# A change to a kernel

A Trainium2 kernel in raw Bass. Each change is traced through the code before it is run; then its result is given, and at the end why.

## The inputs

From the reference program:

~~~python
kernel_name = 'mk_adaln_d1_jaxref_r4_22f9aa'
~~~

The reference program's inputs, by name, type and shape:

~~~text
L0_attn_x: float32 [2, 1024, 512]
L0_attn_Wq: float32 [512, 512]
L0_attn_Wk: float32 [32, 512]
L0_attn_Wv: float32 [32, 512]
L0_attn_Wo: float32 [512, 512]
L0_attn_w_pre: float32 [512]
L0_attn_w_qn: float32 [32]
L0_attn_w_kn: float32 [32]
L0_ffn_router_weight: float32 [64, 512]
L0_ffn_e_bias: float32 [64]
L0_ffn_w_gate: float32 [64, 512, 176]
L0_ffn_w_up: float32 [64, 512, 176]
L0_ffn_w_down: float32 [64, 176, 512]
L0_ffn_sh_gate: float32 [512, 176]
L0_ffn_sh_up: float32 [512, 176]
L0_ffn_sh_down: float32 [176, 512]
L0_c: float32 [2, 512]
L0_wmod: float32 [512, 3072]
~~~

## The kernel

This version passes the check below. Parts that the changes do not touch are left out, as marked.

~~~python
import concourse.bass as bass
from concourse import mybir
from contextlib import ExitStack
B, S, D = 2, 1024, 512
H, HD = 16, 32
P = 128
NTOK = B * S
TPB = S // P
NT = NTOK // P
CH = 512
TPC = CH // P
QC = S // CH
KC = D // P
GH = 4
NG = H // GH
E, EI, TOPK, GROUPS, TOPG = 64, 176, 8, 8, 4
CAP = 2 * 1024 * TOPK // E
HALVES = CAP // P
NSLOT = E * CAP
ROUTED_SCALE = 2.5
LN_EPS, RMS_EPS = 1e-5, 1e-6
# ... lines 22 to 25 left out
UNITS_B = sum(NG * 2 * TPC * (qc + 1) for qc in range(QC))
PVS_B = UNITS_B // 2
# ... lines 28 to 34 left out
def build_program(nc, x, c_t, wmod, wq_t, wkv_t, wo_t, w_pre, w_qn, w_kn, router_t, e_bias,
                  gate_up, w_down, sh_gate_up, sh_down, consts, masks, tokids, slot_init, out):
    f32, f32r, bf16, i32 = mybir.dt.float32, mybir.dt.float32r, mybir.dt.bfloat16, mybir.dt.int32
    ALU, ACT, AX = mybir.AluOpType, mybir.ActivationFunctionType, mybir.AxisListType
# ... lines 39 to 44 stand in the diff
        def sem(name):
            return ctx.enter_context(nc.semaphore(name))
        def sb(where, name, shape, dt=f32):
# ... lines 48 to 57 stand in the diff
        upper_b = sb(ctx, "upper_b", [P, P], bf16)
        ones_b = sb(ctx, "ones_b", [P, P], bf16)
        ones = sb(ctx, "ones", [P, HD])
        mhalf = sb(ctx, "mhalf", [P, NT + 1])
# ... lines 62 to 69 left out
        att = ExitStack()
        kpad = sb(att, "kpad", [P, GH, S], f32r)
        qs = sb(att, "qs", [P, 2, H, P])
        wq = sb(att, "wq", [P, KC, D])
# ... lines 74 to 76 left out
        qh = sb(att, "qh", [P, H, HD])
        qpT = sb(att, "qpT", [P, NG, P], f32r)
        qk = sb(att, "qk", [P, H + 1, HD])
        t1 = sb(att, "t1", [P, H + 1, HD])
        t2 = sb(att, "t2", [P, H + 1, HD])
        qr = sb(att, "qr", [P, H + 1, HD])
        xn = sb(att, "xn", [P, 2, D])
        hT = sb(att, "hT", [P, 2, KC, P])
# ... lines 85 to 93 stand in the diff
        wpre = sb(pre, "wpre", [P, KC])
        silu_c = sb(pre, "silu_c", [P, KC, B])
        st = sb(pre, "st", [P, NT, 6])
        pre.close()
# ... lines 98 to 129 left out
        qT = sb(att, "qT", [P, H, CH], f32r)
        probs = sb(att, "probs", [P, 2, GH, CH])
        h2 = sb(att, "h2", [P, 2, D])
        h2T = sb(att, "h2T", [P, 2, KC, P])
        kT = sb(att, "kT", [P, S], f32r)
        v_sb = sb(att, "v_sb", [P, TPB, HD])
        oT = sb(att, "oT", [P, QC, NG, CH])
        osq = sb(att, "osq", [P, CH])
        scratch = sb(att, "scratch", [P, CH])
        st2 = sb(att, "st2", [P, 2, 6])
        mv2 = sb(att, "mv2", [P, 2, 2])
        ve2 = sb(att, "ve2", [P, 2])
        rstd2 = sb(att, "rstd2", [P, 2])
        oms = sb(att, "oms", [P, TPC])
        orstd = sb(att, "orstd", [P, QC, TPC])
# ... lines 145 to 151 stand in the diff
        pay = sb(att, "pay", [P, TPB], i32)
        att.close()
        moe = ExitStack()
# ... lines 155 to 181 left out
        fin_acc = sb(fin, "fin_acc", [P, NT // TPC, TPC, D])
        fin.close()
        ps = ctx.enter_context(nc.psum_tensor("ps", [P, 8, 512], f32))
# ... lines 185 to 190 stand in the diff
        erow = con[:, C_EROW:C_TRI]
        tri = con[:, C_TRI:C_TRASH].rearrange("p (a b) -> p a b", b=GROUPS)
        trash = con[:, C_TRASH:NCONST].rearrange("p (t j) -> p t j", j=TOPK)
        s_mod_in = sem("s_mod_in")
        s_rows_in = [sem(f"s_rows_in{k}") for k in range(2)]
        s_small = sem("s_small")
        s_x = sem("s_x")
        s_slot_init = sem("s_slot_init")
        s_init = sem("s_init")
        s_weights = sem("s_weights")
        s_h2_out = [sem(f"s_h2_out{p}") for p in range(2)]
        s_wts, s_wts_out = sem("s_wts"), sem("s_wts_out")
        s_slot = sem("s_slot")
        s_slots_in = sem("s_slots_in")
        s_sh_w = sem("s_sh_w")
        s_wu = [sem(f"s_wu{p}") for p in range(2)]
        s_wd = [sem(f"s_wd{p}") for p in range(2)]
        s_xg = [sem(f"s_xg{p}") for p in range(2)]
        s_eg = [sem(f"s_eg{p}") for p in range(2)]
# ... lines 210 to 217 stand in the diff
             "max", "nmax", "st", "qT"))
        s_sc, s_exp, s_mask, s_pv, s_on, s_sq = (sem("s_" + n) for n in ("sc", "exp", "mask", "pv", "on", "sq"))
        (s_oss, s_oms, s_orstd, s_at, s_atd, s_var2, s_rstd2, s_h2, s_h2t, s_h2T, s_lg, s_ex, s_sel, s_pos,
         s_pay) = (sem("s_" + n) for n in (
             "oss", "oms", "orstd", "at", "atd", "var2", "rstd2", "h2", "h2t", "h2T", "lg", "ex", "sel", "pos",
             "pay"))
        s_T, s_xa, s_xd, s_gu, s_act, s_hidden, s_hh, s_hid, s_dn, s_ya, s_yd = (sem("s_e" + n) for n in (
            "T", "xa", "xd", "gu", "act", "hidden", "hh", "hid", "dn", "ya", "yd"))
        s_guh, s_gul, s_dh, s_dl, s_dp, s_shh, s_shl = (sem("s_" + n) for n in (
            "guh", "gul", "dh", "dl", "dp", "shh", "shl"))
        s_from, s_to, s_fin = sem("s_from"), sem("s_to"), sem("s_fin")
        s_ot = sem("s_ot")
        s_yfree = sem("s_yfree")
        s_step = sem("s_step")
        def hold(eng, semaphore, value):
            eng.wait_ge(semaphore, value)
            eng.sem_inc(s_step, 1)
        def xtile(t):
# ... lines 236 to 241 stand in the diff
        SLOTTED = 16 * TPB * TOPK
        block = ctx.enter_context(nc.Block())
        @block.sync
        def _(sp):
            sp.dma_start(ct_s[:, :, :], c_t).then_inc(s_mod_in, 16)
            wv = wmod.rearrange("(c p) n -> p c n", p=P)
            xv = x.rearrange("(t p) n -> p t n", p=P)
            sp.dma_start(wmod_s[:, :, 0:2 * D], wv[:, :, 0:2 * D]).then_inc(s_mod_in, 16)
            for c in range(4):
                sp.dma_start(xres[:, 4 * c:4 * c + 4, :], xv[:, 4 * c:4 * c + 4, :]).then_inc(s_x, 16)
            for k in range(2):
# ... lines 253 to 258 stand in the diff
                         zeros[:, 0:D + E].unsqueeze(1).to_broadcast([P, EXTRA // P, D + E])).then_inc(s_init, 16)
            sp.dma_start(acc_dram.rearrange("(t p) n -> p t n", p=P),
                         zeros[:, 0:D].unsqueeze(1).to_broadcast([P, (NTOK + EXTRA) // P, D])).then_inc(s_init, 16)
            with sp.Fori(0, B) as b:
                with sp.Fori(0, TPC) as ii:
                    t = b * TPB + ii
                    sp.wait_ge(s_h2, t + 1)
                    sp.dma_start(h2_dram[ds(t * P, P), 0:D], h2[:, 0, :]).then_inc(s_h2_out[0], 16)
                for ii in range(TPC):
                    t = b * TPB + (TPC + ii)
                    sp.wait_ge(s_h2, t + 1)
                    sp.dma_start(h2_dram[ds(t * P, P), 0:D], h2[:, ii % 2, :]).then_inc(s_h2_out[ii % 2], 16)
                sp.wait_ge(s_wts, b + 1)
                sp.dma_start(h2_dram[ds(b * S, S), D:D + E].rearrange("(t p) e -> p t e", p=P), wts[:, :, :])\
                  .then_inc(s_wts_out, 16)
            sp.wait_ge(s_lg, NT)
            sp.dma_start(sh_gu[:, :, :], sh_gate_up).then_inc(s_sh_w, 16)
# ... lines 276 to 297 left out
            with sp.Fori(0, E // 2 - 1) as i:
                for p in range(2):
# ... lines 300 to 302 left out
                    sp.wait_ge(s_dl, e + 1)
                    sp.wait_ge(s_dp, e + 1)
                    load_down(e + 2, p)
            sp.wait_ge(s_added, 16 * HALVES * E)
            av = acc_dram[0:NTOK, :].rearrange("(t p) n -> p t n", p=P)
            for c in range(NT // TPC):
                sp.dma_start(fin_acc[:, c, :, :], av[:, TPC * c:TPC * c + TPC, :]).then_inc(s_fin_in[c], 16)
            sp.wait_ge(s_out, 16 * (NT // TPC))
        @block.gpsimd
        def _(pool):
            def inv_sqrt(dst, src, n):
                return pool.tensor_tensor(dst, src, mhalf[:, 0:n], ALU.pow)
            def fill_slots(ii):
                for j in range(TOPK):
                    pool.indirect_dma_start(
                        out=slot_dram, out_offset=bass.IndirectOffsetOnAxis(ap=idx8[:, ii, j:j + 1], axis=0),
                        in_=pay[:, ii:ii + 1], in_offset=None).then_inc(s_slot, 16)
# ... lines 320 to 325 stand in the diff
                inv_sqrt(rr[:, :], ms[:, :], H + 1).then_inc(s_rr, 1)
# ... lines 327 to 366 stand in the diff
            pool.wait_ge(s_pay, B + 1)
            for i in range(TPB):
                fill_slots(i)
            pool.wait_ge(s_slot, SLOTTED * (B + 1))
# ... lines 371 to 373 left out
            pool.wait_ge(s_wts_out, 16 * B)
            pool.wait_ge(s_init, 32)
            def gather(e, q):
                hold(pool, s_xd, e + (NSH - 1))
                pool.tensor_copy(from_ix[q][:, :], slots[:, ds(e * HALVES, HALVES)]).then_inc(s_from, 1)
# ... lines 379 to 415 left out
        def _(act):
# ... lines 417 to 422 left out
            act.dma_start(wkn_s[:, :], w_kn.unsqueeze(0).to_broadcast([P, HD])).then_inc(s_small, 16)
            act.dma_start(wq[:, :, :], wq_t).then_inc(s_weights, 16)
# ... lines 425 to 428 left out
            act.activation(silu_c[:, :, :], ct_s[:, :, :], ACT.Silu).then_inc(s_silu, 1)
            def modulate(b, i):
# ... lines 431 to 433 left out
                for cc in range(KC):
                    last = act.activation(hT[:, i % 2, cc, :], ps[:, 6, cc * P:(cc + 1) * P], ACT.Identity,
                                          bias=mcol[:, 0, cc, ds(b, 1)], scale=mcol[:, 1, cc, ds(b, 1)])
                last.then_inc(s_hT, 1)
            def project(b, i):
                t = b * TPB + i
# ... lines 440 to 452 stand in the diff
                    last = act.activation(kpad[r, j, i * P:i * P + P], ps[r, 7, P:2 * P], ACT.Copy)
                last.then_inc(s_packT, 1)
            def stack(b, i):
                ii = i % TPC
# ... lines 457 to 479 stand in the diff
                act.wait_ge(s_h2t, t + 1)
                act.activation(h2T[:, slot, :, :], ps[:, bank, :].rearrange("p (c t) -> p c t", t=P), ACT.Copy)\
                   .then_inc(s_h2T, 1)
            with act.Fori(0, B) as b:
                hold(act, s_wts_out, b * 16)
                modulate(b, 0)
                modulate(b, 1)
                project(b, 0)
# ... lines 488 to 501 stand in the diff
                hold(act, s_lg, (b + 1) * TPB)
                act.activation(ex[:, :, :], ps[:, 7, :].rearrange("p (t e) -> p t e", e=E), ACT.Exp,
                               scale=-1.0).then_inc(s_ex, 1)
            flat = "p a n -> p (a n)"
            def rows_hi(n, p):
                hold(act, s_gu, n + 1)
                act.wait_ge(s_T, n + 3)
                act.activation(x_hi[p][:, :, :].rearrange(flat), pair(0).rearrange(flat), ACT.Copy).then_inc(s_xa, 1)
# ... lines 510 to 540 left out
            def step(n, p):
# ... lines 542 to 574 left out
        def _(pe):
            pe.wait_ge(s_silu, 1)
            for m in range(2):
                for cc in range(KC):
                    for k in range(KC):
                        col = (m * KC + cc) * B
# ... lines 581 to 598 stand in the diff
            pe.sem_inc(s_pv, 2)
            def turn_x(b, i):
                t = b * TPB + i
                pe.wait_ge(s_hT, t)
# ... lines 603 to 606 left out
            def project(b, i, step):
                t = b * TPB + i
                cc = step % KC
# ... lines 610 to 616 stand in the diff
                    if step == 2 * KC - 1:
                        last.then_inc(s_q, 1)
            def pack(b, i):
# ... lines 620 to 704 stand in the diff
                for g in range(NG):
                    last = pe.matmul(ps[:, bank, :], rows_t[:, g, :], wo[:, g, :], start=(g == 0), stop=(g == NG - 1))
                last.then_inc(s_at, 1)
            def turn(t, bank, slot):
# ... lines 709 to 726 left out
            def count(b):
                pe.wait_ge(s_sel, b + 1)
                for i in range(TPB):
                    dst = ps[:, 7, i * E:(i + 1) * E]
# ... lines 731 to 735 left out
            with pe.Fori(0, B) as b:
                turn_x(b, 0)
                turn_x(b, 1)
                pe.wait_ge(s_pay, b + 1)
                for step in range(2 * KC):
                    project(b, 0, step)
                turn_x(b, 2)
                pe.wait_ge(s_qk, b * TPB + 1)
# ... lines 744 to 758 stand in the diff
            pe.sem_inc(s_T, 2)
            pe.sem_inc(s_gu, 2)
            pe.sem_inc(s_dn, 2)
# ... lines 762 to 770 left out
            def up(n, p, w_hi, w_lo):
# ... lines 772 to 777 left out
                def products(to, k):
                    dst, col, wide = to
# ... lines 780 to 838 left out
        def _(dve):
# ... lines 840 to 849 left out
            dve.tensor_copy(bias_b[:, :], mask_s[:, 0:P])
            dve.tensor_copy(upper_b[:, :], mask_s[:, P:2 * P])
            dve.drain()
            dve.memset(ks[:, 3 * HD:3 * HD + 2], 1.0)
# ... lines 854 to 863 stand in the diff
            dve.tensor_scalar(mcol[:, 1, :, :], cols[:, 1, :, :], 1.0, None, ALU.add).then_inc(s_modv, 1)
            dve.wait_ge(s_x, 64)
            for t in range(NT):
                dve.bn_stats(st[:, t, :], xres[:, t, :])
            dve.memset(pay[:, :], 0)
            dve.tensor_scalar(idx8[:, :, :], trash, -1.0, None, ALU.add).then_inc(s_pay, 1)
            dve.drain()
            for t in range(NT):
# ... lines 872 to 901 stand in the diff
                t = b * TPB + i
                dve.tensor_scalar(xn[:, i % 2, :], xtile(t), mv[:, ds(t, 1), 0], rstd[:, ds(t, 1)],
                                  ALU.subtract, ALU.mult).then_inc(s_xn, 1)
            def rotate(b, i):
                t = b * TPB + i
                half = HD // 2
                shape = [P, H + 1, half]
                dve.drain()
                dve.wait_ge(s_qk, t + 1)
# ... lines 911 to 913 left out
                dve.tensor_tensor(t2[:, :, half:HD], qk[:, :, 0:half],
                                  sin[:, i, half:HD].unsqueeze(1).to_broadcast(shape), ALU.mult).then_inc(s_rope, 1)
# ... lines 916 to 923 left out
            def split(b, i):
                t = b * TPB + i
                q_parts = qs[:, i % 2, :, :]
# ... lines 927 to 934 left out
                dve.wait_ge(s_pack, t)
# ... lines 936 to 942 left out
                dve.tensor_tensor(ks[:, HD:2 * HD].bitcast(f32r), t1[:, H, :], ks[:, 0:HD], ALU.subtract)\
                   .then_inc(s_parts, 1)
            def row_max(b, i):
                t = b * TPB + i
# ... lines 947 to 988 stand in the diff
                                         ALU.mult, ALU.mult).then_inc(s_atd, 1)
                dve.drain()
                xt = xtile(t)
                dve.tensor_tensor(xt, xt, scratch[:, :], ALU.add)
                dve.drain()
                dve.bn_stats(st2[:, slot, :], xt)
                dve.drain()
                dve.bn_aggr(mv2[:, slot, :], st2[:, slot, :])
                dve.drain()
                dve.tensor_scalar(ve2[:, slot:slot + 1], mv2[:, slot, 1:2], LN_EPS, None, ALU.add).then_inc(s_var2, 1)
            def shift(b, qc, ii, slot):
                t = b * TPB + (ii + qc * TPC)
                row = h2[:, slot, :]
                dve.wait_ge(s_rstd2, t + 1)
                dve.wait_ge(s_init, 32)
                dve.wait_ge(s_h2_out[slot], (b * STORED[slot] + (ii if qc == 0 else TPC * (1 - slot) + ii // 2)) * 16)
                dve.wait_ge(s_h2t, b * TPB + (ii if qc == 0 else TPC + max(ii - 1, 0)))
                dve.tensor_scalar(row, xtile(t), mv2[:, slot, 0:1], rstd2[:, slot:slot + 1], ALU.subtract, ALU.mult)
                dve.drain()
                dve.tensor_tensor(row, row, rows(b, cscale), ALU.mult)
                dve.drain()
                dve.tensor_tensor(row, row, rows(b, sbias), ALU.add).then_inc(s_h2, 1)
            def route(b):
# ... lines 1012 to 1095 left out
                dve.scalar_tensor_tensor(idx8[:, :, :], key8[:, :, :], -1.0, miss8[:, :, :], ALU.add, ALU.add)\
                   .then_inc(s_pay, 1)
            dve.wait_ge(s_rstd, 1)
            with dve.Fori(0, B) as b:
                normalise(b, 0)
                normalise(b, 1)
                rotate(b, 0)
                normalise(b, 2)
                for i in range(TPB):
# ... lines 1105 to 1114 stand in the diff
                        residual(b, 1, ii + 1, OUT_BANKS[ii + 1], (ii + 1) % 2)
                    shift(b, 1, ii, ii % 2)
                route(b)
# ... lines 1118 to 1121 left out
            dve.sem_inc(s_hidden, 2)
            flat = "p a n -> p (a n)"
# ... lines 1124 to 1126 left out
            def rows_lo(n, p):
                dve.wait_ge(s_xa, n + 1)
                lo_part(x_lo[p], pair(0), x_hi[p]).then_inc(s_xd, 1)
# ... lines 1130 to 1152 left out
            def step(n, p, expert=None):
# ... lines 1154 to 1212 left out
def shape_constants(np):
# ... lines 1214 to 1230 left out
    slot = (NTOK + (np.arange(E * HALVES) % HALVES)[None, :] * P + p[:, None]).astype(np.int32)
    return con, masks, tokid, slot
def kernel(**inputs):
# ... lines 1234 to 1238 left out
    con, masks, tokid, slot = shape_constants(np)
# ... lines 1240 to 1269 left out
~~~

## The check

Each version is built for the chip and then run in the instruction-level simulator with its race detector on. The run must end, and the outputs must be finite and agree with the reference within bounds. A version can fail by a data race, a semaphore race, a deadlock, NaN or inf, wrong values, a read of memory that it has not written, or a refusal by the build. The simulator fills memory that was never written with NaN and refuses most reads of bytes that still belong to an earlier tile.

## Change 1, to the kernel above

~~~diff
--- before.py
+++ after.py
@@ -39,6 +39,7 @@
     ds = bass.ds
     h2_dram = nc.dram_tensor("h2_dram", [NTOK + EXTRA, D + E], f32).ap()
     acc_dram = nc.dram_tensor("acc_dram", [NTOK + EXTRA, D], f32).ap()
+    rows_dram = nc.dram_tensor("rows_dram", [B, 4 * D], f32).ap()
     slot_dram = nc.dram_tensor("slot_dram", [NSLOT + TPB * TOPK * P, 1], i32).ap()
     ctx = ExitStack()
     with ctx:
@@ -48,10 +49,7 @@
             return where.enter_context(nc.sbuf_tensor(name, shape, dt))
         xres = sb(ctx, "xres", [P, NT, D])
         con = sb(ctx, "con", [P, NCONST])
-        ga = sb(ctx, "ga", [P, B, D])
-        sbias = sb(ctx, "sbias", [P, B, D])
-        cscale = sb(ctx, "cscale", [P, B, D])
-        gb = sb(ctx, "gb", [P, B, D])
+        mods = sb(ctx, "mods", [P, 4, B, D])
         mcol = sb(ctx, "mcol", [P, 2, KC, B])
         ident_b = sb(ctx, "ident_b", [P, P], bf16)
         bias_b = sb(ctx, "bias_b", [P, P], bf16)
@@ -85,9 +83,9 @@
         pre = ExitStack()
         wmod_s = sb(pre, "wmod_s", [P, KC, 6 * D])
         ct_s = sb(pre, "ct_s", [P, KC, B])
-        csb = sb(pre, "csb", [P, KC, B, P])
-        gate_t = sb(pre, "gate_t", [P, D])
-        gate_a = sb(pre, "gate_a", [P, D])
+        gate_t = sb(pre, "gate_t", [B, D])
+        gate_a = sb(pre, "gate_a", [B, D])
+        mod_rows = sb(pre, "mod_rows", [B, 4, D])
         mask_s = sb(pre, "mask_s", [P, 2 * P])
         wqn_s = sb(pre, "wqn_s", [P, HD])
         wkn_s = sb(pre, "wkn_s", [P, HD])
@@ -145,7 +143,7 @@
         ssq = sb(att, "ssq", [P, H + 1])
         ms = sb(att, "ms", [P, H + 1])
         rr = sb(att, "rr", [P, H + 1])
-        nmax = sb(att, "nmax", [P, H])
+        nmax = sb(att, "nmax", [P, 2, H])
         seen = sb(att, "seen", [P, E])
         seen_b = sb(att, "seen_b", [P, E], bf16)
         idx8 = sb(att, "idx8", [P, TPB, TOPK], i32)
@@ -185,6 +183,7 @@
         def pair(n):
             return ps[:, 2 * n:2 * n + 2, :]
         o_tile = qh[:, :, :].rearrange("p (g j) d -> p g (j d)", j=GH)
+        ga, sbias, cscale, gb = (mods[:, n, :, :] for n in range(4))
         ident = con[:, C_ID:C_ID + P]
         cos = con[:, C_COS:C_SIN].rearrange("p (t d) -> p t d", d=HD)
         sin = con[:, C_SIN:C_EROW].rearrange("p (t d) -> p t d", d=HD)
@@ -210,8 +209,9 @@
         s_added = sem("s_added")
         s_fin_in = [sem(f"s_fin_in{c}") for c in range(NT // TPC)]
         s_out = sem("s_out")
-        s_silu, s_csb, s_mod, s_modv, s_ready = (sem(n) for n in ("s_silu", "s_csb", "s_mod", "s_modv", "s_ready"))
+        s_silu, s_mod, s_modv, s_ready = (sem(n) for n in ("s_silu", "s_mod", "s_modv", "s_ready"))
         s_zero = sem("s_zero")
+        s_rows, s_rows_out, s_gates = sem("s_rows"), sem("s_rows_out"), sem("s_gates")
         (s_var, s_rstd, s_xn, s_xT, s_hT, s_q, s_qk, s_rope, s_ms, s_rr, s_parts, s_pack, s_packT, s_mm,
          s_max, s_nmax, s_st, s_qT) = (sem("s_" + n) for n in (
              "var", "rstd", "xn", "xT", "hT", "q", "qk", "rope", "ms", "rr", "parts", "pack", "packT", "mm",
@@ -236,6 +236,15 @@
             return xres[:, ds(t, 1), :].rearrange("p a n -> p (a n)")
         def rows(b, tile):
             return tile[:, ds(b, 1), :].rearrange("p a n -> p (a n)")
+        BESIDE = (TPC, TPC + 1)
+        KEYS = NG * TPC
+        MAXES = [sum(2 * H if j in BESIDE else H for j in range(i)) for i in range(TPB + 1)]
+        def unit_of(b, qc, g, kt, pr):
+            return b * UNITS_B + qc * (NG * 2 * TPC) + g * (2 * TPC * (qc + 1)) + (2 * kt + pr)
+        def stack_bank(i, q4):
+            return 7 - q4 % 2 if i in BESIDE else 5 + 2 * (q4 % 2)
+        def beside(i, slot):
+            return (i - TPC) * (H // 2) + slot // 2
         AT_PROJECT, AT_TURN, AT_LOGITS = 1, 5, 7
         OUT_BANKS = (4, 6, 2, 3)
         STORED = (TPC + TPC // 2, TPC // 2)
@@ -253,6 +262,12 @@
                 cols = slice((2 + 2 * k) * D, (4 + 2 * k) * D)
                 sp.dma_start(wmod_s[:, :, cols], wv[:, :, cols]).then_inc(s_rows_in[k], 16)
             sp.dma_start(slot_dram[0:NSLOT, :].rearrange("(p s) c -> p (s c)", p=P), slot_init).then_inc(s_slot_init, 16)
+            sp.wait_ge(s_rows, 1)
+            sp.dma_start(rows_dram, mod_rows[:, :, :].rearrange("b n d -> b (n d)")).then_inc(s_rows_out, 16)
+            sp.wait_ge(s_rows_out, 16)
+            for b in range(B):
+                sp.dma_start(mods[:, :, b, :], rows_dram[b, :].rearrange("(n d) -> n d", d=D).unsqueeze(0)
+                             .to_broadcast([P, 4, D])).then_inc(s_gates, 16)
             sp.wait_ge(s_zero, 1)
             zeros = h2[:, :, :].rearrange("p a n -> p (a n)")
             sp.dma_start(h2_dram[NTOK:NTOK + EXTRA, :].rearrange("(t p) n -> p t n", p=P),
@@ -320,6 +335,8 @@
             pool.wait_ge(s_ready, 1)
             pool.wait_ge(s_var, 1)
             inv_sqrt(rstd[:, :], ve[:, :], NT).then_inc(s_rstd, 1)
+            pool.wait_ge(s_rows_out, 16)
+            pool.memset(h2[:, :, :], 0.0).then_inc(s_zero, 1)
             pool.wait_ge(s_slot_init, 16)
             def head_rms(b, i):
                 hold(pool, s_ms, b * TPB + (i + 1))
@@ -327,40 +344,34 @@
             def tile_rstd(t, slot):
                 hold(pool, s_var2, t + 1)
                 inv_sqrt(rstd2[:, slot:slot + 1], ve2[:, slot:slot + 1], 1).then_inc(s_rstd2, 1)
-            def causal(b, qc):
-                kts = TPC * (qc + 1)
-                if qc == 1:
-                    hold(pool, s_pack, (b + 1) * TPB)
-                with pool.Fori(0, NG) as g:
-                    if qc == 1:
-                        hold(pool, s_at, b * TPB + g)
-                        pool.tensor_copy(o_tile[:, :, :], oT[:, 0, :, ds(g * P, P)]).then_inc(s_ot, 1)
-                        tile_rstd(b * TPB + g, 0)
-                    for dd in range(TPC):
-                        kt = TPC * qc + dd
-                        unit = b * UNITS_B + qc * (NG * 2 * TPC) + g * (2 * kts) + 2 * kt
-                        hold(pool, s_exp, unit + 4)
-                        tile = probs[:, kt % 2, :, dd * P:dd * P + P]
-                        pool.affine_select(out=tile, in_=tile, compare_op=ALU.is_ge, fill=0.0, base=0,
-                                           pattern=[[0, GH], [1, P]], channel_multiplier=-1).then_inc(s_mask, 1)
+            def causal(b, qc, g, kt):
+                hold(pool, s_exp, unit_of(b, qc, g, kt, 0) + 4)
+                dd = kt - TPC * qc
+                tile = probs[:, kt % 2, :, dd * P:dd * P + P]
+                pool.affine_select(out=tile, in_=tile, compare_op=ALU.is_ge, fill=0.0, base=0,
+                                   pattern=[[0, GH], [1, P]], channel_multiplier=-1).then_inc(s_mask, 1)
             def row_rms(b, qc):
                 hold(pool, s_oms, b * QC + (qc + 1))
                 inv_sqrt(orstd[:, qc, :], oms[:, :], TPC).then_inc(s_orstd, 1)
             with pool.Fori(0, B) as b:
-                for i in range(TPC + 2):
-                    head_rms(b, i)
-                    if i == 0:
-                        hold(pool, s_pay, b + 1)
-                    if i < TPC:
-                        fill_slots(i)
-                causal(b, 0)
-                row_rms(b, 0)
-                fill_slots(TPC)
-                fill_slots(TPC + 1)
-                for i in range(TPC + 2, TPB):
-                    head_rms(b, i)
+                head_rms(b, 0)
+                hold(pool, s_pay, b + 1)
+                for i in range(TPB):
+                    if i + 1 < TPB:
+                        head_rms(b, i + 1)
+                    if i in BESIDE:
+                        for k in range(beside(i, 0), beside(i, H)):
+                            causal(b, 0, k // TPC, k % TPC)
+                    if i == BESIDE[1]:
+                        row_rms(b, 0)
                     fill_slots(i)
-                causal(b, 1)
+                hold(pool, s_pack, (b + 1) * TPB)
+                with pool.Fori(0, NG) as g:
+                    hold(pool, s_at, b * TPB + g)
+                    pool.tensor_copy(o_tile[:, :, :], oT[:, 0, :, ds(g * P, P)]).then_inc(s_ot, 1)
+                    tile_rstd(b * TPB + g, 0)
+                    for kt in range(TPC, 2 * TPC):
+                        causal(b, 1, g, kt)
                 row_rms(b, 1)
                 for ii in range(TPC):
                     tile_rstd(b * TPB + (TPC + ii), ii % 2)
@@ -440,13 +451,13 @@
                 hold(act, s_rope, t)
                 hold(act, s_on, b * (QC * NG))
                 act.wait_ge(s_q, t + 1)
-                act.activation(qk[:, 0:H, :], ps[:, 4, :].rearrange("p (h d) -> p h d", d=HD), ACT.Copy)
+                act.activation(qk[:, 0:H, :], ps[:, 6 if i - 2 in BESIDE else 4, :].rearrange("p (h d) -> p h d", d=HD), ACT.Copy)
                 act.activation(qk[:, H, :], ps[:, 7, 0:HD], ACT.Copy)
                 act.activation(v_sb[:, i, :], ps[:, 7, HD:2 * HD], ACT.Copy).then_inc(s_qk, 1)
             def pack(b, i):
                 t = b * TPB + i
                 act.wait_ge(s_pack, t + 1)
-                act.activation(qpT[:, :, :], ps[:, 5, :].rearrange("p (g t) -> p g t", t=P), ACT.Copy)
+                act.activation(qpT[:, :, :], ps[:, 6 if i in BESIDE else 5, :].rearrange("p (g t) -> p g t", t=P), ACT.Copy)
                 act.activation(kT[:, i * P:i * P + P], ps[:, 7, 0:P], ACT.Copy)
                 for j in range(GH):
                     r = slice(HD * j, HD * j + HD)
@@ -457,23 +468,24 @@
                 for q4 in range(NG):
                     act.wait_ge(s_st, (b * TPB + i) * NG + q4 + 1)
                     act.activation(qT[:, GH * q4:GH * q4 + GH, ii * P:ii * P + P],
-                                   ps[:, 5 + 2 * (q4 % 2), :].rearrange("p (g t) -> p g t", t=P), ACT.Copy)\
+                                   ps[:, stack_bank(i, q4), :].rearrange("p (g t) -> p g t", t=P), ACT.Copy)\
                        .then_inc(s_qT, 1)
             act.wait_ge(s_modv, 1)
+            act.wait_ge(s_rows_out, 16)
             act.sem_inc(s_exp, 2)
+            def exponentials_of(b, qc, g, kt, buffers):
+                off = max(0, kt - TPC * qc) * P
+                pv = b * PVS_B + qc * (NG * TPC) + g * (TPC * (qc + 1)) + kt
+                hold(act, s_pv, pv + 1)
+                for pr in range(2):
+                    hold(act, s_sc, unit_of(b, qc, g, kt, pr) + 1)
+                    act.activation(probs[:, kt % 2, 2 * pr:2 * pr + 2, off:CH],
+                                   pair(buffers[pr])[:, :, off:CH], ACT.Exp).then_inc(s_exp, 1)
             def exponentials(b, qc):
-                kts = TPC * (qc + 1)
                 with act.Fori(0, NG) as g:
-                    for kt in range(kts):
-                        off = max(0, kt - TPC * qc) * P
-                        pv = b * PVS_B + qc * (NG * TPC) + g * kts + kt
-                        hold(act, s_pv, pv + 1)
-                        for pr in range(2):
-                            unit = b * UNITS_B + qc * (NG * 2 * TPC) + g * (2 * kts) + (2 * kt + pr)
-                            act.wait_ge(s_sc, unit + 1)
-                            act.activation(probs[:, kt % 2, 2 * pr:2 * pr + 2, off:CH],
-                                           pair(pr)[:, :, off:CH], ACT.Exp).then_inc(s_exp, 1)
-                        if qc == 1 and kt == AT_TURN + 1:
+                    for kt in range(TPC * (qc + 1)):
+                        exponentials_of(b, qc, g, kt, (0, 1))
+                        if kt == AT_TURN + 1:
                             rows_T(b * TPB + g, 6, 0, b * TPB + g)
             def rows_T(t, bank, slot, routed):
                 hold(act, s_lg, routed)
@@ -488,14 +500,18 @@
                 modulate(b, 2)
                 project(b, 1)
                 for i in range(TPB):
-                    if i == TPC:
-                        exponentials(b, 0)
                     pack(b, i)
+                    if i in BESIDE:
+                        for k in range(beside(i, 0), beside(i, H)):
+                            exponentials_of(b, 0, k // TPC, k % TPC, (0, 0))
                     if i + 2 < TPB:
                         project(b, i + 2)
                     if i + 3 < TPB:
                         modulate(b, i + 3)
-                    stack(b, i)
+                    if i == BESIDE[1]:
+                        stack(b, i - 1)
+                    if i != BESIDE[0]:
+                        stack(b, i)
                 exponentials(b, 1)
                 for ii in range(TPC):
                     rows_T(b * TPB + (TPC + ii), ii % 2, ii % 2, b * TPB + (TPC + max(ii - 1, 0)))
@@ -581,18 +597,12 @@
                         last = pe.matmul(ps[:, 0, col:col + B], wmod_s[:, k, m * D + cc * P:m * D + (cc + 1) * P],
                                          silu_c[:, k, :], start=(k == 0), stop=(k == KC - 1))
             last.then_inc(s_mod, 1)
-            pe.wait_ge(s_csb, 1)
             for n, m in enumerate((2, 3, 4, 5)):
                 pe.wait_ge(s_rows_in[n // 2], 16)
-                for b in range(B):
-                    u = n * B + b
-                    if u >= 4:
-                        pe.wait_ge(s_modv, u - 2)
-                    for k in range(KC):
-                        last = pe.matmul(ps[:, 1 + u % 4, :], csb[:, k, b, :], wmod_s[:, k, m * D:(m + 1) * D],
-                                         start=(k == 0), stop=(k == KC - 1))
-                    last.then_inc(s_mod, 1)
-            pe.wait_ge(s_modv, 9)
+                for k in range(KC):
+                    last = pe.matmul(ps[0:B, 1 + n, :], silu_c[:, k, :], wmod_s[:, k, m * D:(m + 1) * D],
+                                     start=(k == 0), stop=(k == KC - 1))
+                last.then_inc(s_mod, 1)
             pe.wait_ge(s_small, 112)
             pe.wait_ge(s_weights, 64)
             pe.wait_ge(s_ready, 2)
@@ -610,7 +620,7 @@
                 if step == 0:
                     pe.wait_ge(s_hT, t + 1)
                 if step < KC:
-                    pe.matmul(ps[:, 4, :], hT[:, i % 2, cc, :], wq[:, cc, :], start=(cc == 0), stop=(cc == KC - 1))
+                    pe.matmul(ps[:, 6 if i - 2 in BESIDE else 4, :], hT[:, i % 2, cc, :], wq[:, cc, :], start=(cc == 0), stop=(cc == KC - 1))
                 else:
                     last = pe.matmul(ps[:, 7, 0:2 * HD], hT[:, i % 2, cc, :], wkv[:, cc, :],
                                      start=(cc == 0), stop=(cc == KC - 1))
@@ -620,85 +630,109 @@
                 t = b * TPB + i
                 pe.wait_ge(s_parts, t + 1)
                 pe.wait_ge(s_qk, t + min(2, TPB - i))
-                pe.wait_ge(s_qT, t * NG)
+                pe.wait_ge(s_qT, (t - 1 if i == BESIDE[1] else t) * NG)
+                if i == BESIDE[1]:
+                    pe.wait_ge(s_hT, t + 3)
                 pe.transpose(ps[:, 7, 0:P], ks[:, :], ident)
                 pe.transpose(ps[:, 7, P:2 * P], kh4[:, :, :].rearrange("p j d -> p (j d)"), ident)
                 for g in range(NG):
-                    last = pe.transpose(ps[:, 5, g * P:(g + 1) * P], qh[:, GH * g:GH * g + GH, :].rearrange("p j d -> p (j d)"), ident)
+                    last = pe.transpose(ps[:, 6 if i in BESIDE else 5, g * P:(g + 1) * P],
+                                        qh[:, GH * g:GH * g + GH, :].rearrange("p j d -> p (j d)"), ident)
                 last.then_inc(s_pack, 1)
             def row_max(b, i):
                 t = b * TPB + i
                 pe.wait_ge(s_packT, t + 1)
                 width = (i + 1) * P
                 step = 2 if width <= 512 else 1
+                reduced = b * MAXES[TPB] + MAXES[i]
                 for h in range(H):
                     if i < TPB - 2 and h % 2:
                         project(b, i + 2, h // 2)
-                    buf = h // step
-                    if h % step == 0:
-                        pe.wait_ge(s_max, t * H + max(buf - 1, 0) * step)
-                    flat = pair(buf % 2).rearrange("p a n -> p (a n)")
-                    at = (h % step) * 512
-                    for lo in range(0, width, 512):
-                        hi = min(lo + 512, width)
-                        pe.matmul(flat[:, at + lo:at + hi], qpT[:, h // GH, :], kpad[:, h % GH, lo:hi], start=True,
-                                  stop=(hi < width))
-                    pe.matmul(flat[:, at + width - P:at + width], ident_b[:, :], bias_b[:, :], start=False, stop=True)\
-                      .then_inc(s_mm, 1)
+                    query, heads_k = qpT[:, h // GH, :], kpad[:, h % GH, :]
+                    if i in BESIDE:
+                        pe.wait_ge(s_max, reduced + max(2 * h - 1, 0))
+                        pe.matmul(ps[:, 2, :], query, heads_k[:, 0:512], start=True, stop=True).then_inc(s_mm, 1)
+                        pe.wait_ge(s_max, reduced + 2 * h)
+                        pe.matmul(ps[:, 3, 0:width - 512], query, heads_k[:, 512:width], start=True, stop=False)
+                        last = ps[:, 3, width - P - 512:width - 512]
+                    else:
+                        buf = h // step
+                        if h % step == 0:
+                            pe.wait_ge(s_max, reduced + max(buf - 1, 0) * step)
+                        flat = pair(buf % 2).rearrange("p a n -> p (a n)")
+                        at = (h % step) * 512
+                        for lo in range(0, width, 512):
+                            hi = min(lo + 512, width)
+                            pe.matmul(flat[:, at + lo:at + hi], query, heads_k[:, lo:hi], start=True, stop=(hi < width))
+                        last = flat[:, at + width - P:at + width]
+                    pe.matmul(last, ident_b[:, :], bias_b[:, :], start=False, stop=True).then_inc(s_mm, 1)
+                    if i in BESIDE:
+                        k = beside(i, h)
+                        scores(b, 0, k // TPC, k % TPC, h % 2, 0, 2)
+                        behind = k - 2 + h % 2
+                        if behind >= 0:
+                            (values if h % 2 else sums)(b, 0, behind // TPC, behind % TPC)
             def stack(b, i):
                 t = b * TPB + i
                 pe.wait_ge(s_nmax, t + 1)
                 if i < TPB - 2:
                     pe.wait_ge(s_qk, t + 3)
+                if i == BESIDE[0]:
+                    pe.wait_ge(s_hT, t + 4)
+                if i == BESIDE[1]:
+                    pe.wait_ge(s_qT, t * NG)
                 for q4 in range(NG):
                     if q4 >= 2:
                         pe.wait_ge(s_qT, t * NG + (q4 - 1))
                     for j in range(GH):
-                        last = pe.transpose(ps[:, 5 + 2 * (q4 % 2), j * P:(j + 1) * P], qs[:, i % 2, GH * q4 + j, :], ident)
+                        last = pe.transpose(ps[:, stack_bank(i, q4), j * P:(j + 1) * P], qs[:, i % 2, GH * q4 + j, :], ident)
                     last.then_inc(s_st, 1)
-            def attend(b, qc):
-                kts = TPC * (qc + 1)
-                hold(pe, s_qT, (b * TPB + (qc + 1) * TPC) * NG)
-                def scores(g, kt):
-                    off = max(0, kt - TPC * qc) * P
-                    for pr in range(2):
-                        unit = b * UNITS_B + qc * (NG * 2 * TPC) + g * (2 * kts) + (2 * kt + pr)
-                        hold(pe, s_exp, unit + 1)
-                        for jj in range(2):
-                            last = pe.matmul(ps[:, 2 * pr + jj, off:CH], kT[:, kt * P:kt * P + P],
-                                             qT[:, ds(g * GH + (2 * pr + jj), 1), off:CH], start=True, stop=True)
-                        last.then_inc(s_sc, 1)
-                def values(g, kt):
-                    off = max(0, kt - TPC * qc) * P
-                    unit = b * UNITS_B + qc * (NG * 2 * TPC) + g * (2 * kts) + 2 * kt
-                    if kt == 0:
-                        pe.wait_ge(s_on, b * (QC * NG) + qc * NG + g)
-                    if kt >= TPC * qc:
-                        pe.wait_ge(s_mask, b * (QC * NG * TPC) + qc * (NG * TPC) + g * TPC + (kt - TPC * qc + 1))
-                    else:
-                        pe.wait_ge(s_exp, unit + 4)
-                    for bank, left in ((4, v_sb[:, kt, :]), (5, ones[:, :])):
-                        for j in range(GH):
-                            last = pe.matmul(ps[HD * j:HD * j + HD, bank, off:CH], left, probs[:, kt % 2, j, off:CH],
-                                             start=(kt == 0), stop=(kt == kts - 1))
-                    last.then_inc(s_pv, 1)
+            def scores(b, qc, g, kt, pr, buffer, free):
+                off = max(0, kt - TPC * qc) * P
+                hold(pe, s_exp, unit_of(b, qc, g, kt, pr) + free)
+                for jj in range(2):
+                    last = pe.matmul(ps[:, 2 * buffer + jj, off:CH], kT[:, kt * P:kt * P + P],
+                                     qT[:, ds(g * GH + (2 * pr + jj), 1), off:CH], start=True, stop=True)
+                last.then_inc(s_sc, 1)
+            def accumulate(qc, kt, bank, left):
+                off = max(0, kt - TPC * qc) * P
+                for j in range(GH):
+                    last = pe.matmul(ps[HD * j:HD * j + HD, bank, off:CH], left, probs[:, kt % 2, j, off:CH],
+                                     start=(kt == 0), stop=(kt == TPC * (qc + 1) - 1))
+                return last
+            def values(b, qc, g, kt):
+                if kt == 0:
+                    pe.wait_ge(s_on, b * (QC * NG) + qc * NG + g)
+                if kt >= TPC * qc:
+                    pe.wait_ge(s_mask, b * (QC * NG * TPC) + qc * (NG * TPC) + g * TPC + (kt - TPC * qc + 1))
+                else:
+                    pe.wait_ge(s_exp, unit_of(b, qc, g, kt, 0) + 4)
+                accumulate(qc, kt, 4, v_sb[:, kt, :])
+            def sums(b, qc, g, kt):
+                accumulate(qc, kt, 5, ones[:, :]).then_inc(s_pv, 1)
+            def attend(b):
+                kts = 2 * TPC
+                hold(pe, s_qT, (b + 1) * (TPB * NG))
                 with pe.Fori(0, NG) as g:
                     for kt in range(kts):
-                        scores(g, kt)
+                        for pr in range(2):
+                            scores(b, 1, g, kt, pr, pr, 1)
                         if kt:
-                            values(g, kt - 1)
-                        if qc == 1 and kt == AT_PROJECT:
+                            values(b, 1, g, kt - 1)
+                            sums(b, 1, g, kt - 1)
+                        if kt == AT_PROJECT:
                             pe.wait_ge(s_ot, b * NG + (g + 1))
                             out_project(o_tile, 6)
-                        if qc == 1 and kt == AT_TURN:
+                        if kt == AT_TURN:
                             turn(b * TPB + g, 6, 0)
-                        if qc == 1 and kt == AT_LOGITS:
+                        if kt == AT_LOGITS:
                             logits(b * TPB + g, g, 0)
-                    values(g, kts - 1)
+                    values(b, 1, g, kts - 1)
+                    sums(b, 1, g, kts - 1)
             def square_sums(b, qc):
                 pe.wait_ge(s_sq, b * (QC * NG) + (qc + 1) * NG)
                 for ii in range(TPC):
-                    last = pe.matmul(ps[:, 6 - qc, ii:ii + 1], osq[:, ii * P:ii * P + P], ones[:, 0:1],
+                    last = pe.matmul(ps[:, 5 * qc, ii:ii + 1], osq[:, ii * P:ii * P + P], ones[:, 0:1],
                                      start=True, stop=True)
                 last.then_inc(s_oss, 1)
             def out_project(rows_t, bank):
@@ -744,15 +778,22 @@
                 for step in range(2 * KC):
                     project(b, 1, step)
                 for i in range(TPB):
-                    if i == TPC:
-                        attend(b, 0)
-                        square_sums(b, 0)
                     pack(b, i)
                     row_max(b, i)
                     if i + 3 < TPB:
+                        if i in BESIDE:
+                            pe.wait_ge(s_qk, b * TPB + (i + 3))
                         turn_x(b, i + 3)
-                    stack(b, i)
-                attend(b, 1)
+                    if i == BESIDE[1]:
+                        sums(b, 0, NG - 1, TPC - 2)
+                        values(b, 0, NG - 1, TPC - 1)
+                        sums(b, 0, NG - 1, TPC - 1)
+                        stack(b, i - 1)
+                    if i != BESIDE[0]:
+                        stack(b, i)
+                    if i == BESIDE[1]:
+                        square_sums(b, 0)
+                attend(b)
                 square_sums(b, 1)
                 finish_chunk(b)
                 count(b)
@@ -854,10 +895,6 @@
             dve.scalar_tensor_tensor(wkq[:, :], wqn_s[:, :], float(HD) ** -0.5, wkn_s[:, :], ALU.mult, ALU.mult)
             dve.drain()
             dve.sem_inc(s_ready, 1)
-            dve.wait_ge(s_silu, 1)
-            for k in range(KC):
-                last = dve.tensor_copy(csb[:, k, :, :], silu_c[:, k, :].unsqueeze(2).to_broadcast([P, B, P]))
-            last.then_inc(s_csb, 1)
             dve.wait_ge(s_mod, 1)
             cols = ps[:, 0, 0:2 * KC * B].rearrange("p (m c b) -> p m c b", m=2, c=KC)
             dve.tensor_copy(mcol[:, 0, :, :], cols[:, 0, :, :])
@@ -872,30 +909,27 @@
                 dve.bn_aggr(mv[:, t, :], st[:, t, :])
             dve.drain()
             dve.tensor_scalar(ve[:, :], mv[:, :, 1], LN_EPS, None, ALU.add).then_inc(s_var, 1)
-            for n, dst in enumerate((ga, sbias, cscale, gb)):
-                for b in range(B):
-                    u = n * B + b
-                    dve.wait_ge(s_mod, u + 2)
-                    src = ps[:, 1 + u % 4, :]
-                    if dst is sbias:
-                        dve.tensor_copy(dst[:, b, :], src).then_inc(s_modv, 1)
-                    elif dst is cscale:
-                        dve.tensor_scalar(dst[:, b, :], src, 1.0, None, ALU.add).then_inc(s_modv, 1)
-                    else:
-                        dve.drain()
-                        dve.tensor_scalar(gate_t[:, :], src, 0.0, 0.5, ALU.is_ge, ALU.subtract)
-                        dve.drain()
-                        dve.scalar_tensor_tensor(gate_a[:, :], gate_t[:, :], 2.0, src, ALU.mult, ALU.mult)\
-                           .then_inc(s_modv, 1)
-                        dve.drain()
-                        dve.tensor_scalar(gate_a[:, :], gate_a[:, :], 0.25, 2.0, ALU.max, ALU.mult)
-                        dve.drain()
-                        dve.tensor_tensor(dst[:, b, :], gate_t[:, :], gate_a[:, :], ALU.mult)
             dve.wait_ge(s_weights, 64)
             for cc in range(KC):
                 dve.tensor_scalar(wo[:, cc, :], wo[:, cc, :], wpre[:, cc:cc + 1], None, ALU.mult)
-            dve.memset(h2[:, :, :], 0.0).then_inc(s_zero, 1)
+            for n in range(4):
+                dve.wait_ge(s_mod, n + 2)
+                src, dst = ps[0:B, 1 + n, :], mod_rows[:, n, :]
+                if n == 1:
+                    dve.tensor_copy(dst, src)
+                elif n == 2:
+                    dve.tensor_scalar(dst, src, 1.0, None, ALU.add)
+                else:
+                    dve.drain()
+                    dve.tensor_scalar(gate_t[:, :], src, 0.0, 0.5, ALU.is_ge, ALU.subtract)
+                    dve.drain()
+                    dve.scalar_tensor_tensor(gate_a[:, :], gate_t[:, :], 2.0, src, ALU.mult, ALU.mult)
+                    dve.drain()
+                    dve.tensor_scalar(gate_a[:, :], gate_a[:, :], 0.25, 2.0, ALU.max, ALU.mult)
+                    dve.drain()
+                    dve.tensor_tensor(dst, gate_t[:, :], gate_a[:, :], ALU.mult)
             dve.drain()
+            dve.sem_inc(s_rows, 1)
             dve.sem_inc(s_ready, 1)
             def normalise(b, i):
                 dve.wait_ge(s_xT, b * TPB + max(i - 1, 0))
@@ -947,42 +981,54 @@
                 q_parts = qs[:, i % 2, :, :]
                 width = (i + 1) * P
                 step = 2 if width <= 512 else 1
+                reduced = b * MAXES[TPB] + MAXES[i]
                 for h in range(0, H, step):
                     if h == 12 and i + 3 < TPB:
                         normalise(b, i + 3)
-                    dve.wait_ge(s_mm, t * H + (h + step))
-                    buf = pair(h // step % 2)
-                    scores = buf[:, :, 0:width] if step == 2 else buf.rearrange("p a n -> p (a n)")[:, 0:width]
-                    dve.tensor_reduce(nmax[:, h:h + step], scores, AX.X, ALU.max, negate=True).then_inc(s_max, step)
-                dve.drain()
-                dve.tensor_copy(q_parts[:, :, 3 * HD].bitcast(f32r), nmax[:, :])
-                dve.drain()
-                dve.tensor_tensor(q_parts[:, :, 3 * HD + 1].bitcast(f32r), nmax[:, :], q_parts[:, :, 3 * HD],
+                    if i in BESIDE:
+                        k = beside(i, h) - 2
+                        if h % 2 and k >= 0 and k % TPC == TPC - 1:
+                            divide(b, 0, k // TPC)
+                        for half, n in enumerate((512, width - 512)):
+                            dve.wait_ge(s_mm, reduced + (2 * h + half + 1))
+                            dve.tensor_reduce(nmax[:, half, h:h + 1], ps[:, 2 + half, 0:n], AX.X, ALU.max, negate=True)\
+                               .then_inc(s_max, 1)
+                    else:
+                        dve.wait_ge(s_mm, reduced + (h + step))
+                        buf = pair(h // step % 2)
+                        scores = buf[:, :, 0:width] if step == 2 else buf.rearrange("p a n -> p (a n)")[:, 0:width]
+                        dve.tensor_reduce(nmax[:, 0, h:h + step], scores, AX.X, ALU.max, negate=True).then_inc(s_max, step)
+                dve.drain()
+                if i in BESIDE:
+                    dve.tensor_tensor(nmax[:, 0, :], nmax[:, 0, :], nmax[:, 1, :], ALU.min)
+                    dve.drain()
+                dve.tensor_copy(q_parts[:, :, 3 * HD].bitcast(f32r), nmax[:, 0, :])
+                dve.drain()
+                dve.tensor_tensor(q_parts[:, :, 3 * HD + 1].bitcast(f32r), nmax[:, 0, :], q_parts[:, :, 3 * HD],
                                   ALU.subtract).then_inc(s_nmax, 1)
-            def divide(b, qc):
-                kts = TPC * (qc + 1)
+            def begin_squares(b, qc):
                 dve.wait_ge(s_oss, b * QC + qc)
                 dve.memset(osq[:, :], 0.0)
                 dve.drain()
-                with dve.Fori(0, NG) as g:
-                    if qc == 1:
-                        residual(b, 0, g, 6, 0)
-                        shift(b, 0, g, 0)
-                    dve.wait_ge(s_pv, b * PVS_B + qc * (NG * TPC) + g * kts + (kts + 2))
-                    dve.reciprocal(scratch[:, :], ps[:, 5, :])
-                    dve.drain()
-                    row = oT[:, qc, ds(g, 1), :].rearrange("p a n -> p (a n)")
-                    dve.tensor_tensor(row, ps[:, 4, :], scratch[:, :], ALU.mult).then_inc(s_on, 1)
-                    dve.drain()
-                    dve.tensor_tensor(scratch[:, :], row, row, ALU.mult)
-                    dve.drain()
-                    dve.tensor_tensor(osq[:, :], osq[:, :], scratch[:, :], ALU.add).then_inc(s_sq, 1)
-                    dve.drain()
+            def divide(b, qc, g):
+                kts = TPC * (qc + 1)
+                dve.wait_ge(s_pv, b * PVS_B + qc * (NG * TPC) + g * kts + (kts + 2))
+                dve.reciprocal(scratch[:, :], ps[:, 5, :])
+                dve.drain()
+                row = oT[:, qc, ds(g, 1), :].rearrange("p a n -> p (a n)")
+                dve.tensor_tensor(row, ps[:, 4, :], scratch[:, :], ALU.mult).then_inc(s_on, 1)
+                dve.drain()
+                dve.tensor_tensor(scratch[:, :], row, row, ALU.mult)
+                dve.drain()
+                dve.tensor_tensor(osq[:, :], osq[:, :], scratch[:, :], ALU.add).then_inc(s_sq, 1)
+                dve.drain()
+            def mean_square(b, qc):
                 dve.wait_ge(s_oss, b * QC + (qc + 1))
-                dve.tensor_scalar(oms[:, :], ps[:, 6 - qc, 0:TPC], 1.0 / D, RMS_EPS, ALU.mult, ALU.add)\
+                dve.tensor_scalar(oms[:, :], ps[:, 5 * qc, 0:TPC], 1.0 / D, RMS_EPS, ALU.mult, ALU.add)\
                    .then_inc(s_oms, 1)
             def residual(b, qc, ii, bank, slot):
                 t = b * TPB + (ii + qc * TPC)
+                dve.wait_ge(s_gates, 32)
                 dve.wait_ge(s_orstd, b * QC + (qc + 1))
                 dve.wait_ge(s_at, t + 1)
                 dve.scalar_tensor_tensor(scratch[:, :], ps[:, bank, :], orstd[:, qc, ds(ii, 1)], rows(b, ga),
@@ -1105,10 +1151,18 @@
                     split(b, i)
                     if i + 1 < TPB:
                         rotate(b, i + 1)
-                    if i == TPC:
-                        divide(b, 0)
+                    if i == BESIDE[0]:
+                        begin_squares(b, 0)
                     row_max(b, i)
-                divide(b, 1)
+                    if i == BESIDE[1]:
+                        divide(b, 0, NG - 1)
+                        mean_square(b, 0)
+                begin_squares(b, 1)
+                with dve.Fori(0, NG) as g:
+                    residual(b, 0, g, 6, 0)
+                    shift(b, 0, g, 0)
+                    divide(b, 1, g)
+                mean_square(b, 1)
                 residual(b, 1, 0, OUT_BANKS[0], 0)
                 for ii in range(TPC):
                     if ii + 1 < TPC:
~~~

### Trace

**Step 1. Inventory, in diff order.**
- DRAM `rows_dram` [2, 2048] is added. `mods` [P,4,B,D] replaces four row tiles.
- In `pre`, `csb` goes, `gate_t` and `gate_a` shrink to 2 partitions, and `mod_rows` [2,4,512] comes in. `nmax` gets two halves.
- `s_csb` is removed; `s_rows`, `s_rows_out` and `s_gates` are added.
- Helpers are added: `BESIDE` = (4, 5), `MAXES`, `unit_of`, `stack_bank`, `beside`.
- SP stores `mod_rows`, then broadcasts it into `mods`. Pool now clears `h2`.
- Pool, ACT, PE and DVE interleave the first query chunk's attention with `row_max` of tiles 4 and 5, on banks 0 and 1 (scores), 2 and 3 (maxima), 4 and 5 (values, sums), 6 and 7 (project, pack, stack).
- ACT and PE move `stack` of tile 4 behind `row_max` of tile 5.
- PE computes modulation rows into `ps[0:B, 1 + n, :]`. DVE reworks the gates, the divides and `residual`.

**Step 2. Modulation rows.** PE increments `s_mod` once, then four times, to 5. DVE waits `n + 2` = 2..5, one bank (1..4) per n, so no bank is reused. The removed `pe.wait_ge(s_modv, 9)` is replaced by the kept `pe.wait_ge(s_ready, 2)`; its second increment follows DVE's last PSUM read and a drain. M=2 with K=128 and N=512 is one bank per matmul, which is legal.

**Step 3. Does the store or broadcast race?** DVE drains and increments `s_rows`; SP waits 1, stores, waits `s_rows_out` 16, then loads. The Trainium skill's DMA page says a dependent DMA must wait for the first one's full count, and that wait is present. `residual` waits `s_gates` 32, the total of both loads, before reading `ga`; `shift` follows it on DVE.

**Step 4. Reused `pre` bytes.** Buffers allocated after `pre.close()` may cover `mod_rows`. Pool's `h2` memset waits `s_rows_out` 16, and so does ACT before its attention writes. PE's reads of `wmod_s` and `silu_c` precede `s_mod` 5, hence `s_rows`. The printed accesses are ordered; the omitted allocations between are not guessed at.

**Step 5. Counts of `s_mm` and `s_max`.** `MAXES[4]` = 64, `MAXES[5]` = 96, `MAXES[6]` = 128, `MAXES[8]` = 160. In tile 4, head 1, PE waits reduced+1 before bank 2 (head 0's first half read) and reduced+2 before bank 3. At head 15 the waits are 29 and 30. DVE waits reduced+2h+1 and +2h+2. These agree, and `min` of the negated halves is the right combination.

**Step 6. Attention pipeline: a deadlock?** `s_exp` starts at 2, so `scores` with `free` 2 waits for the previous unit's exponential, as a single buffer needs. At k=5 (tile 4, h=10) PE issues scores(5,0) and then sums(3). DVE at h=11 runs `divide(b, 0, 0)`, needing `s_pv` 6 = 2 + 4 sums, already issued. PE at h=11 then does values(4), which waits `s_on` 1 from that divide. Tile 5 repeats this at h=3 (g=1, sums(7) issued at h=2) and h=11 (g=2). The last unit is k=15: sums(14), values(15), sums(15) follow the loop. `exp(k)` waits `s_pv` k+1, that is sums(0..k-2), and sums(k-2) issues right after scores(k,0). No cycle appears.

**Step 7. Banks 6 and 7 around tile 4.** `pack(b, 4)` writes bank 6; `turn_x(b, 6)` wrote it earlier and `modulate(6)` read it. `pack` waits `s_qT` 16, and ACT's `stack(3)` follows `modulate(6)`. `project(b, 6)` runs in `row_max(4)` after `s_packT`, into banks 6 (q) and 7 (k, v). `turn_x(b, 7)` waits `s_qk` 7, ACT's copy of that projection. `pack(b, 5)` waits `s_hT` 8 and `s_qk` 7. All are ordered.

**Step 8. Banks 6 and 7 around tile 5: is `project(b, 7)` read before they are overwritten?** In `row_max(b, 5)`, `if i < TPB - 2 and h % 2` holds (5 < 6), so all eight steps of `project(b, 7)` run. Queries go to bank 6 since `i - 2` = 5 is in `BESIDE`; k and v go to `ps[:, 7, 0:2 * HD]`. ACT's `project(b, 7)` reads both and raises `s_qk` to 8 (b=0).

After the loop PE runs sums(14), values(15), sums(15), and then `stack(b, i - 1)`, which is `stack(b, 4)`. Its `stack_bank` is `7 - q4 % 2`: q4=0 writes all of bank 7, q4=1 bank 6. Its waits with t=4 are:
- `s_nmax` 5: DVE's tile 4, long past.
- `s_qk` t + 3 = 7: ACT's copy of projection 6, not 7.
- `s_hT` t + 4 = 8: `modulate(7)`, which ACT ran in its tile-4 trip.
- `s_qT` is waited only for tile 5; the q4>=2 waits come after both banks have been written.

**Step 9. Could another edge order it?** values(15) waits `s_mask`, which waits the exponential of k=15. ACT's order in trip 5 is `pack(5)`, exponentials 8..15, `project(7)`, `stack(4)`, `stack(5)`. So the mask shows only that ACT reached the point before `project(7)`. `s_on` for g=3 dates from divide 2. `stack(b, 5)` does wait `s_qk` 8, but it is issued after `stack(b, 4)`. Nothing orders PE's transposes into banks 7 and 6 behind ACT's three reads of them. The old order had `stack(4)` before `project(7)`, where 7 was the right count.

**Step 10. Consequence.** The Trainium skill's PSUM page says a TensorE write and a ScalarE read of one bank and quadrant need a semaphore between them, and that the hardware does not arbitrate. Pool's mask and PE's two groups give ACT some time, so values might survive, but no semaphore makes the read precede the write. A race detector looks for exactly that.

**Step 11. Remaining places.** `square_sums(b, 0)` writes bank 0 after the exponentials of k=15, through the mask wait. DVE's `mean_square` reads bank 0 and `begin_squares(b, 1)` comes later on the same queue. Pool's `head_rms(i + 1)` precedes the causal work, so `split(5)` is fed.

**Step 12. Weighing.** Every other traced place closes. The unguarded overwrite in `stack(b, 4)` is met in the first batch on every schedule, as a missing order. The forecast is a data race on PSUM banks 7 and 6 between PE's tile-4 stack and ACT's tile-7 projection copy; wrong values would be secondary.

Verdict before the run: it fails with a data race (chance of passing: 7 in 100).

### Result

The version failed with a data race.

~~~text
PsumBankConflict: PSUM bank conflict (core 0): PE WRITE(ps) and the earlier Activation READ(ps) both use PSUM bank 7, partitions 0-31, and nothing orders them: the earlier instruction is Activation instruction #152 and engine PE is only synchronized with Activation instructions through #149.
Prior Instruction I-1749 : ACT Activation out=[dt.float32@v_sb_set+224:[[256, 128], [1, 32]]] in=[dt.float32@ps_set+3616:[[4096, 128], [1, 32]], 0, 1, 0] func=ActivationFunctionType.Copy  update:S[s_qk]++1
Current Instruction I-3507 :  PE Matmult wait:S[s_hT]>=R[PE_tmp_3134] out=[dt.float32@ps_set+3584:[[4096, 128], [1, 128]]] in=[dt.float32@con_set:[[832, 128], [1, 128]], dt.float32@qs_set:[[4096, 128], [1, 128]]] start_tensor_calc=True stop_tensor_calc=True is_transpose=True tile_size=(128, 128) tile_position=(0, 0) 
~~~

## Trying a fix

Step 8 found it: Activation #152 is tile 7's `v_sb` copy, the bank 7 READ; I-3507 is the first transpose of PE's `stack(b, 4)`. PE is synchronized only through #149. For `BESIDE[0]`, `s_qk` must reach `t + 4`, covering bank 6 too.

~~~diff
--- before.py
+++ after.py
@@ -680,4 +680,5 @@
                 if i == BESIDE[0]:
                     pe.wait_ge(s_hT, t + 4)
+                    pe.wait_ge(s_qk, t + 4)
                 if i == BESIDE[1]:
                     pe.wait_ge(s_qT, t * NG)
~~~

At tile 4 the added count is 8 in the first batch, raised by the last copy of projection 7, so both banks are read before the transposes. A deadlock is the new risk, but `project(b, 7)` on ACT needs only `s_q` 8, `s_rope` 7 and the exponentials, all fed by work PE issued earlier. `split(6)` writes `qs` only after `mean_square`, hence after the moved stack. A hidden fault in left-out lines remains possible. Chance of passing: 85 in 100.

The patched version passed the check.

The run confirms that the added wait removes the conflict and that no deadlock or second fault shows in the simulator; the patched version was not run on a chip. It is a cure: PE's tile-4 stack gives up only its freedom to run ahead of the copies it must follow. The kept `pe.wait_ge(s_hT, t + 4)` adds nothing, with or without the patch, since `pack(b, 5)` already waits for `s_hT` 8 earlier on PE.

## Why change 1 failed

The deciding rule is from the Trainium skill's PSUM page: a TensorE write and a ScalarE read of one bank and quadrant need a semaphore between them.

In the kernel before the change, `stack(4)` came before projection 7 on both PE and ACT, so 7 sufficed: the last copy ahead of that stack was projection 6's.

A chip does not arbitrate such a collision, and the transpose can overwrite k and v before the copy, so harm is possible there too (not run).

The trace in hindsight. The forecast was right, and by the real cause. Step 8 decided it and holds, and step 9 shut the other edges; the message's instruction numbers fit the ACT order given there, the last exponential and then three copies.

Recounted and confirmed: `MAXES` 64, 96, 128, 160; `s_mod` 5; `s_pv` 6 for the first divide; `s_hT` 8.

Step 4 rested on left-out allocations, as it said. Step 10's remark that values might survive is a guess that no run settles. The patched version, differing only by this wait, settles the doubts of steps 2 to 7 and 11 for the simulator.

To carry over. When a producer is moved behind later work on shared PSUM banks, recount each semaphore threshold it carries against the last reader now preceding it; a count right for the old order may name the reader one tile too early.
